# A change to a kernel

A Trainium2 kernel in Tile for eight cores. Each change is traced through the code before it is run; then its result is given, and at the end why.

## The inputs

From the reference program:

~~~python
kernel_name = 'mk_adaln_d1_jaxref_r8_c2e7fd'
_drawn_inputs = setup_float32
def setup_float32(seed: int=0):
    np.random.seed(seed)
    _w = jnp.asarray
    def _L0_attn_setup():
        import jax, jax.numpy as jnp
        import numpy as np
        B, L, C = (2, 512, 128)
        H, WIN = (16, 128)
        D = C // H
        key = jax.random.key(0)
        ks = jax.random.split(key, 9)
        s = 0.02
        return {'x': jax.random.normal(ks[0], (B, L, C), jnp.float32), 'wq': jax.random.normal(ks[1], (C, C), jnp.float32) * s, 'bq': jnp.zeros((C,), jnp.float32), 'wk': jax.random.normal(ks[2], (C, C), jnp.float32) * s, 'bk': jnp.zeros((C,), jnp.float32), 'wv': jax.random.normal(ks[3], (C, C), jnp.float32) * s, 'bv': jnp.zeros((C,), jnp.float32), 'wo': jax.random.normal(ks[4], (C, C), jnp.float32) * s, 'bo': jnp.zeros((C,), jnp.float32)}
    _L0_attn_in = _L0_attn_setup()
    def _L0_ffn_setup():
        import jax, jax.numpy as jnp
        import numpy as np
        W_SCALE = 0.02
        TOP_K = 2
        key = jax.random.key(0)
        ks = jax.random.split(key, 5)
        B, S, H, I, E = (2, 128, 128, 512, 8)
        return {'x': jax.random.normal(ks[0], (B, S, H), dtype=jnp.float32), 'gate': jax.random.normal(ks[1], (H, E), dtype=jnp.float32) * W_SCALE, 'experts_w1': jax.random.normal(ks[2], (E, H, I), dtype=jnp.float32) * W_SCALE, 'experts_w2': jax.random.normal(ks[3], (E, I, H), dtype=jnp.float32) * W_SCALE, 'experts_w3': jax.random.normal(ks[4], (E, H, I), dtype=jnp.float32) * W_SCALE}
    _L0_ffn_in = _L0_ffn_setup()
    _L0_c = _w((lambda *s: np.random.randn(*s).astype(np.float32) * 0.05)(8, 128))
    _L0_wmod = _w((lambda *s: np.random.randn(*s).astype(np.float32) * 0.05)(128, 6 * 128) * 128 ** (-0.5))
    _d = {'L0_attn_x': _L0_attn_in['x'], 'L0_attn_wq': _L0_attn_in['wq'], 'L0_attn_bq': _L0_attn_in['bq'], 'L0_attn_wk': _L0_attn_in['wk'], 'L0_attn_bk': _L0_attn_in['bk'], 'L0_attn_wv': _L0_attn_in['wv'], 'L0_attn_bv': _L0_attn_in['bv'], 'L0_attn_wo': _L0_attn_in['wo'], 'L0_attn_bo': _L0_attn_in['bo'], 'L0_ffn_gate': _L0_ffn_in['gate'], 'L0_ffn_experts_w1': _L0_ffn_in['experts_w1'], 'L0_ffn_experts_w2': _L0_ffn_in['experts_w2'], 'L0_ffn_experts_w3': _L0_ffn_in['experts_w3'], 'L0_c': _L0_c, 'L0_wmod': _L0_wmod}
    _x0 = _d['L0_attn_x']
    _d['L0_attn_x'] = jax.random.normal(jax.random.fold_in(jax.random.key(0), 1), (8, 256, 128), dtype=_x0.dtype)
    del _x0
    return _d
def setup_float32(seed=0):
    import zlib
    import numpy as np
    out = dict(_drawn_inputs(seed))
    spreads = {'L0_attn_bq': (0.0, 0.8),
     'L0_attn_bk': (0.0, 0.8),
     'L0_attn_bv': (0.0, 0.8),
     'L0_attn_bo': (0.0, 0.323)}
    factors = {'L0_attn_wq': 8.0,
     'L0_attn_wk': 8.0,
     'L0_attn_wv': 8.0,
     'L0_attn_wo': 8.0,
     'L0_ffn_gate': 8.0,
     'L0_ffn_experts_w1': 8.0,
     'L0_ffn_experts_w2': 8.0,
     'L0_ffn_experts_w3': 8.0}
    for name, (base, spread) in spreads.items():
        noise = np.random.default_rng([zlib.crc32(name.encode()), seed]).standard_normal(out[name].shape)
        drawn = base * np.exp(spread * noise) if base else spread * noise
        out[name] = jnp.asarray(drawn.astype(out[name].dtype))
    for name, factor in factors.items():
        out[name] = (out[name] * factor).astype(out[name].dtype)
    return out
def setup_inputs():
    return {k: jnp.asarray(v).astype(jnp.bfloat16) for k, v in setup_float32(0).items()}
~~~

## The kernel

This version passes the check below.

~~~python
from contextlib import ExitStack
import ml_dtypes
import numpy as np
import concourse.bass as bass
import concourse.tile as tile
from concourse import mybir
dt = mybir.dt
BF, F32 = dt.bfloat16, dt.float32
AF = mybir.ActivationFunctionType
OP = mybir.AluOpType
SAFE = 1e-30
ALL = ("core_a", "core_b", "hbm")
def input_shard_spec():
    return {"L0_attn_x": (ALL, None, None), "L0_c": (ALL, None)}
C_ID, C_MJ, C_ON, C_MM, C_LO, C_N = 0, 128, 132, 260, 516, 772
def _consts():
    t = np.zeros((128, C_N), np.float32)
    i = np.arange(128)
    t[:, C_ID:C_ID + 128] = np.eye(128)
    for j in range(4):
        t[:, C_ON + 32 * j + 8 * j:C_ON + 32 * j + 8 * j + 8] = 1.0
        t[:, C_MJ + j] = (i % 32) // 8 == j
    t[:, C_MM:C_MM + 128] = i[:, None] <= i[None, :]
    t[:, C_MM + 128:C_MM + 256] = i[:, None] >= i[None, :]
    t[:, C_LO:C_LO + 128] = i[:, None] >= i[None, :]
    t[:, C_LO + 128:C_LO + 256] = i[:, None] <= i[None, :]
    t[64:, C_MM:C_MM + 64] = t[64:, C_MM + 192:C_MM + 256]
    return t.astype(ml_dtypes.bfloat16)
def _counts():
    q = np.arange(256)
    r = np.concatenate([np.zeros(256), np.where(q < 128, 128 - q, q - 127)])
    return r[None].astype(ml_dtypes.bfloat16)
def kernel(tc: tile.TileContext, ins: dict, outs: list) -> None:
    nc = tc.nc
    V, S, G, T = nc.vector, nc.scalar, nc.gpsimd, nc.tensor
    out = outs[0]
    I = {k[3:]: v[:] for k, v in ins.items()}
    cdram = nc.inline_tensor(_consts(), name="ktable")
    ndram = nc.inline_tensor(_counts(), name="kcounts")
    with ExitStack() as st:
        sb = st.enter_context(tc.tile_pool(name="sb", bufs=1))
        pp = st.enter_context(tc.tile_pool(name="pp", bufs=1, space=bass.MemoryType.PSUM))
        def t_(name, shape, d=F32):
            return sb.tile(shape, d, name=name)
        def bank(name, shape):
            return pp.tile(shape, F32, name=name, tag="bank", bufs=7)
        every = [t_("every%d" % t, [128, 8, 128], BF) for t in range(2)]
        okall = t_("okall", [128, 8, 16], BF)
        cc = st.enter_context(tc.collective(replica_groups=[list(range(8))], shared_outs=[e[:] for e in every] + [okall[:]], sems=3))
        st.enter_context(tc.manual_schedule())
        col = lambda a: a.rearrange("(k o) -> k o", o=1)
        row = lambda a: a.rearrange("(o k) -> o k", o=1)
        xi = t_("xi", [128, 2, 128], BF)
        nc.sync.dma_start(xi[:], I["attn_x"].rearrange("b (p t) c -> p (b t) c", t=2))
        ccol = t_("ccol", [128, 1], BF)
        nc.sync.dma_start(ccol[:], I["c"].rearrange("o k -> k o"))
        wmod = t_("wmod", [128, 768], BF)
        nc.sync.dma_start(wmod[:], I["wmod"])
        kt = t_("kt", [128, C_N], BF)
        nc.sync.dma_start(kt[:], cdram[:, :])
        wqkv = t_("wqkv", [128, 4, 128], BF)
        for i, n in enumerate(("wk", "wq", "wv")):
            nc.sync.dma_start(wqkv[:, i], I["attn_" + n])
        bcol = t_("bcol", [128, 2], BF)
        for i, n in enumerate(("bk", "bq")):
            nc.sync.dma_start(bcol[:, i:i + 1], col(I["attn_" + n]))
        bvrow = t_("bvrow", [1, 128], BF)
        nc.sync.dma_start(bvrow[:], row(I["attn_bv"]))
        cnt = t_("cnt", [1, 512], BF)
        nc.sync.dma_start(cnt[:], ndram[:, :])
        bocol = t_("bocol", [128, 1], BF)
        nc.sync.dma_start(bocol[:], col(I["attn_bo"]))
        nc.sync.dma_start(wqkv[:, 3], I["attn_wo"])
        xs = t_("xs", [128, 2, 128], BF)
        nc.sync.dma_start(xs[:], I["attn_x"].rearrange("b (t p) c -> p (b t) c", t=2))
        gate = t_("gate", [128, 8], BF)
        nc.sync.dma_start(gate[:], I["ffn_gate"])
        w1 = t_("w1", [128, 8, 512], BF)
        w3 = t_("w3", [128, 8, 512], BF)
        w2 = t_("w2", [128, 8, 4, 128], BF)
        for e in range(0, 8, 4):
            r = slice(e, e + 4)
            nc.sync.dma_start(w2[:, r], I["ffn_experts_w2"][r].rearrange("e (p q) h -> p e q h", q=4))
            nc.sync.dma_start(w1[:, r], I["ffn_experts_w1"][r].rearrange("e h i -> h e i"))
            nc.sync.dma_start(w3[:, r], I["ffn_experts_w3"][r].rearrange("e h i -> h e i"))
        warm = t_("warm", [128, 512], BF)
        V.memset(warm[:], 0.0)
        mhalf = t_("mhalf", [128, 2])
        V.memset(mhalf[:], -0.5)
        onesr = t_("onesr", [1, 256], BF)
        V.memset(onesr[:], 1.0)
        onesb = t_("onesb", [128, 128], BF)
        G.memset(onesb[:], 1.0)
        vm = t_("vm", [128, 2, 4 * 136], BF)
        G.memset(vm[:], 0.0)
        io = t_("io", [128, 8])
        G.iota(io[:], pattern=[[1, 8]], base=0, channel_multiplier=0, allow_small_or_imprecise_dtypes=True)
        pnd = pp.tile([128, 2, 256], F32, name="pnd", tag="nd", bufs=1)
        def dummy(n, w=256):
            for _ in range(n):
                T.matmul(pnd[:].rearrange("p a q -> p (a q)")[:, 0:w], lhsT=warm[:, 0:128], rhs=warm[:, 0:w], start=True, stop=True)
        dummy(16)
        def warm_up(n, dst, w=128):
            for _ in range(n):
                T.matmul(dst, lhsT=warm[:, 0:128], rhs=warm[:, 0:w], start=True, stop=True, skip_group_check=True)
        def stats(srcs, mv):
            s6 = t_("s6", [128, len(srcs), 6])
            for k, src in enumerate(srcs):
                V.bn_stats(s6[:, k], src)
            for k in range(len(srcs)):
                V.bn_aggr(mv[:, k], s6[:, k])
        def rsqrt(mv, n):
            rs = t_("rs", [128, n])
            V.tensor_scalar(out=rs[:], in0=mv[:, 0:n, 1], scalar1=1e-5, scalar2=None, op0=OP.add)
            G.tensor_tensor(out=rs[:], in0=rs[:], in1=mhalf[:, 0:n], op=OP.pow)
            return rs
        def normed(src, mv, k, rs):
            hn = t_("hn", [128, 128])
            V.tensor_scalar(out=hn[:], in0=src, scalar1=mv[:, k, 0:1], scalar2=rs[:, k:k + 1], op0=OP.subtract, op1=OP.mult)
            return hn
        sb_tile = sb.tile
        uid = [0]
        def t_(name, shape, d=F32):
            uid[0] += 1
            return sb_tile(shape, d, name="%s_%d" % (name, uid[0]))
        mv1 = t_("mv1", [128, 2, 2])
        stats([xi[:, t] for t in range(2)], mv1)
        rs1 = rsqrt(mv1, 2)
        th = t_("th", [128, 1])
        S.activation(th[:], ccol[:], AF.Tanh, scale=0.5)
        scf = t_("scf", [128, 1])
        c2 = t_("c2", [128, 1])
        V.tensor_scalar(out=c2[:], in0=ccol[:], scalar1=0.5, scalar2=None, op0=OP.mult)
        V.scalar_tensor_tensor(out=scf[:], in0=th[:], scalar=1.0, in1=c2[:], op0=OP.add, op1=OP.mult)
        sch = t_("sch", [128, 2], BF)
        V.tensor_copy(out=sch[:, 0:1], in_=scf[:])
        V.tensor_tensor(out=sch[:, 1:2], in0=scf[:], in1=sch[:, 0:1], op=OP.subtract)
        pm = bank("pm", [128, 6])
        for i in range(6):
            for s in range(2):
                T.matmul(pm[:, i:i + 1], lhsT=wmod[:, 128 * i:128 * i + 128], rhs=sch[:, s:s + 1], start=s == 0, stop=s == 1)
        hn1 = [normed(xi[:, t], mv1, t, rs1) for t in range(2)]
        mod = t_("mod", [128, 6])
        V.tensor_copy(out=mod[:], in_=pm[:])
        V.tensor_scalar(out=mod[:, 1::3], in0=mod[:, 1::3], scalar1=1.0, scalar2=None, op0=OP.add)
        idf = t_("idf", [128, 128])
        S.copy(idf[:], kt[:, C_ID:C_ID + 128])
        wf = t_("wf", [128, 3, 128])
        for i in range(3):
            S.copy(wf[:, i], wqkv[:, i])
        mj = t_("mj", [128, 4])
        S.mul(mj[:], kt[:, C_MJ:C_MJ + 4], float(1.0 / np.sqrt(8.0)))
        bqk = t_("bqk", [128, 2])
        S.copy(bqk[:], bcol[:])
        hT = t_("hT", [128, 256])
        kT = t_("kT", [128, 256])
        qm = t_("qm", [128, 4, 256])
        pts = [bank("pt", [128, 128]) for t in range(2)]
        for t in range(2):
            T.transpose(pts[t][:], hn1[t][:], idf[:])
        hTv = hT[:].rearrange("c (p t) -> c t p", t=2)
        V.tensor_scalar(out=hTv[:, 0], in0=pts[0][:], scalar1=mod[:, 1:2], scalar2=mod[:, 0:1], op0=OP.mult, op1=OP.add)
        S.activation(hTv[:, 1], pts[1][:], AF.Identity, scale=mod[:, 1:2], bias=mod[:, 0:1])
        dummy(2, 512)
        pqs, pks = [None, None], [None, None]
        def proj_in(i, t):
            p = bank("pi", [128, 128])
            T.matmul(p[:], lhsT=wf[:, i], rhs=hT[:, 128 * t:128 * t + 128], start=True, stop=True)
            (pks, pqs)[i][t] = p
        def kcopy(t):
            S.activation(kT[:, 128 * t:128 * t + 128], pks[t][:], AF.Identity, bias=bqk[:, 0:1])
        def qmask(t, lo, hi):
            n = hi - lo
            V.scalar_tensor_tensor(out=qm[:, :, 128 * t + lo:128 * t + hi],
                                   in0=pqs[t][:, lo:hi].rearrange("c (o q) -> c o q", o=1).to_broadcast([128, 4, n]),
                                   scalar=bqk[:, 1:2], in1=mj[:].rearrange("c (j o) -> c j o", o=1).to_broadcast([128, 4, n]),
                                   op0=OP.add, op1=OP.mult)
        gc = t_("gc", [128, 3])
        sg2 = t_("sg2", [128, 2])
        ga2 = mod[:, 2::3]
        V.tensor_scalar(out=sg2[:], in0=ga2, scalar1=0.0, scalar2=2.0, op0=OP.is_ge, op1=OP.mult)
        V.tensor_scalar(out=sg2[:], in0=sg2[:], scalar1=1.0, scalar2=None, op0=OP.subtract)
        V.tensor_tensor(out=gc[:, 0:2], in0=ga2, in1=sg2[:], op=OP.mult)
        V.scalar_tensor_tensor(out=gc[:, 0:2], in0=gc[:, 0:2], scalar=0.25, in1=sg2[:], op0=OP.max, op1=OP.mult)
        proj_in(0, 0)
        kcopy(0)
        proj_in(1, 0)
        qmask(0, 64, 128)
        proj_in(0, 1)
        kcopy(1)
        proj_in(1, 1)
        dummy(2, 512)
        qmask(0, 0, 64)
        qmask(1, 0, 128)
        gs = t_("gs", [128, 2, 3], BF)
        dg = t_("dg", [128, 6, 128], BF)
        G.tensor_tensor(out=gc[:, 2:3], in0=gc[:, 0:1], in1=bocol[:], op=OP.mult)
        G.tensor_copy(out=gs[:, 0], in_=gc[:])
        G.tensor_tensor(out=gs[:, 1], in0=gc[:], in1=gs[:, 0], op=OP.subtract)
        def diag(lo, hi):
            V.tensor_tensor(out=dg[:, lo:hi], in0=kt[:, C_ID:C_ID + 128].rearrange("p (o c) -> p o c", o=1).to_broadcast([128, hi - lo, 128]),
                            in1=gs[:].rearrange("p a (b o) -> p (a b) o", o=1)[:, lo:hi].to_broadcast([128, hi - lo, 128]), op=OP.mult)
        ex = t_("ex", [128, 4, 4, 2, 4, 64], BF)
        rden = t_("rden", [128, 256])
        aT = t_("aT", [128, 256])
        QR = [slice(64 * w, 64 * w + 64) for w in range(4)]
        def score(w, dummies=0):
            qb = w // 2
            if w == 3:
                tl = [bank("ps", [128, 4, 64]) for _ in range(4)]
                for g in range(4):
                    pr = slice(32 * g, 32 * g + 32)
                    T.matmul(tl[g][:], lhsT=kT[pr, 128:256], rhs=qm[pr, :, QR[3]], start=True, stop=True, skip_group_check=True)
                return tl
            tl = [bank("ps", [128, 2, 4, 64]) for g in range(4)]
            warm_up(dummies, tl[0][:].rearrange("p a j q -> p (a j q)"), 512)
            for g in range(4):
                pr = slice(32 * g, 32 * g + 32)
                T.matmul(tl[g][:, 0], lhsT=kT[pr, 128 * qb:128 * qb + 128], rhs=qm[pr, :, QR[w]], start=True, stop=True,
                         skip_group_check=True)
            for g in range(4):
                pr = slice(32 * g, 32 * g + 32)
                if w == 0:
                    T.matmul(tl[g][0:64, 1], lhsT=kT[pr, 128:192], rhs=qm[pr, :, QR[0]], start=True, stop=True, skip_group_check=True,
                             tile_position=(32 * g, 0))
                    T.matmul(tl[g][64:128, 1], lhsT=kT[pr, 64:128], rhs=qm[pr, :, QR[3]], start=True, stop=True, skip_group_check=True,
                             tile_position=(32 * g, 64))
                else:
                    kb = 1 - qb
                    T.matmul(tl[g][:, 1], lhsT=kT[pr, 128 * kb:128 * kb + 128], rhs=qm[pr, :, QR[w]], start=True, stop=True,
                             skip_group_check=True)
            return tl
        def exps(w, tl):
            if w == 3:
                for g in range(4):
                    S.activation(ex[:, 3, g, 0], tl[g][:], AF.Exp)
                return
            for g in range(4):
                S.activation(ex[:, w, g], tl[g][:], AF.Exp)
        def mask(w, gs=slice(0, 4)):
            e = ex[:, w, gs, 1]
            V.tensor_tensor(out=e, in0=e, in1=kt[:, C_MM + 64 * w:C_MM + 64 * w + 64].rearrange("p (a b q) -> p a b q", a=1, b=1)
                            .to_broadcast([128, gs.stop - gs.start, 4, 64]), op=OP.mult)
        def av(qs, sl, kp, kb, qw, stop):
            n = len(qs)
            r = slice(64 * qs[0], 64 * qs[0] + 64 * n)
            for j in range(4):
                for k in range(2):
                    for g in range(4):
                        lh = vm[kp, kb, 128 * j + 32 * g:128 * j + 32 * g + 32] if k == 0 else kt[kp, C_ON + 32 * j:C_ON + 32 * j + 32]
                        T.matmul(pnd[32 * g:32 * g + 32, k, r], lhsT=lh, rhs=ex[kp, qw:qw + n, g, sl, j], start=False,
                                 stop=stop and j == 3, skip_group_check=True, tile_position=(kp.start, 32 * g))
        KA, KL, KH = slice(0, 128), slice(0, 64), slice(64, 128)
        def norm_a(lo, hi):
            r = slice(lo, hi)
            V.reciprocal(rden[:, r], pnd[:, 1, r])
            V.tensor_tensor(out=aT[:, r], in0=pnd[:, 0, r], in1=rden[:, r], op=OP.mult)
        def value():
            pv = pnd[:, 0].rearrange("p (b c) -> p b c", b=2)
            for kb in range(2):
                T.matmul(pv[:, kb], lhsT=hT[:, 128 * kb:128 * kb + 128], rhs=wf[:, 2], start=True, stop=False)
                T.matmul(pv[:, kb], lhsT=onesr[:, 0:128], rhs=bvrow[:], start=False, stop=True)
            for kb in range(2):
                V.tensor_copy(
                    out=vm[:, kb].rearrange("p (j x) -> p j x", x=136)[:, :, 0:128].rearrange("p j (g y) -> p j g y", y=32)[:, :, :, 0:8],
                    in_=pv[:, kb].rearrange("p (g j d) -> p j g d", g=4, j=4))
        tl1 = score(1)
        exps(1, tl1)
        diag(0, 6)
        value()
        tl0 = score(0)
        exps(0, tl0)
        mask(1)
        pg = bank("pg", [128, 384])
        warm_up(1, pg[:], 384)
        for i in range(2):
            T.matmul(pg[:], lhsT=onesb[:], rhs=dg[:, 3 * i:3 * i + 3].rearrange("p a c -> p (a c)"), start=i == 0, stop=i == 1)
        T.matmul(pnd[:].rearrange("p a q -> p (a q)"), lhsT=onesr[:, 0:128], rhs=cnt[:], start=True, stop=False, skip_group_check=True)
        av([1], 1, KA, 1, 1, False)
        av([1], 0, KA, 0, 1, True)
        tl2 = score(2)
        exps(2, tl2)
        gg = t_("gg", [128, 3, 128])
        V.tensor_copy(out=gg[:].rearrange("p a c -> p (a c)"), in_=pg[:])
        gbb = t_("gbb", [128, 128], BF)
        G.tensor_copy(out=gbb[:], in_=gg[:, 1])
        wog = t_("wog", [128, 128])
        G.tensor_tensor(out=wog[:], in0=wqkv[:, 3], in1=gg[:, 0], op=OP.mult)
        xb = t_("xb", [128, 2, 128])
        G.tensor_tensor(out=xb[:, 0], in0=xs[:, 0], in1=gg[:, 2], op=OP.add)
        G.tensor_tensor(out=xb[:, 1], in0=xs[:, 1], in1=gg[:, 2], op=OP.add)
        gatef = t_("gatef", [128, 8])
        G.tensor_copy(out=gatef[:], in_=gate[:])
        w2g = t_("w2g", [128, 5, 4, 128], BF)
        def scale_w2(e, h):
            r = slice(2 * h, 2 * h + 2)
            G.tensor_tensor(out=w2g[:, e - 3, r], in0=w2[:, e, r],
                            in1=gbb[:].rearrange("p (o c) -> p o c", o=1).to_broadcast([128, 2, 128]), op=OP.mult)
        for h in range(5):
            scale_w2(3 + h // 2, h % 2)
        h2b = [t_("h2b", [128, 128], BF) for t in range(2)]
        h2f = [t_("h2f", [128, 128]) for t in range(2)]
        x2 = [t_("x2", [128, 128]) for t in range(2)]
        rwt = [t_("rwt", [128, 8]) for t in range(2)]
        def proj(t):
            py = bank("py", [128, 512])
            if t == 0:
                warm_up(1, py[:], 512)
            T.matmul(py[:, 0:128], lhsT=aT[:, 128 * t:128 * t + 128], rhs=wog[:], start=True, stop=True)
            return py[:, 0:128]
        def resid(t, py):
            V.tensor_tensor(out=x2[t][:], in0=py, in1=xb[:, t], op=OP.add)
            mv = t_("mv", [128, 1, 2])
            stats([x2[t][:]], mv)
            return mv, rsqrt(mv, 1)
        def norm2(t, mv, rs):
            hn = t_("hn", [128, 128])
            V.tensor_scalar(out=hn[:], in0=x2[t][:], scalar1=mv[:, 0, 0:1], scalar2=rs[:, 0:1], op0=OP.subtract, op1=OP.mult)
            return hn
        def h2(t, hn):
            pt = bank("pt", [128, 512])
            if t == 0:
                warm_up(1, pt[:], 512)
            T.transpose(pt[:, 0:128], hn[:], idf[:])
            if t == 0:
                S.activation(h2b[t][:], pt[:, 0:128], AF.Identity, scale=mod[:, 4:5], bias=mod[:, 3:4])
            V.tensor_scalar(out=h2f[t][:], in0=pt[:, 0:128], scalar1=mod[:, 4:5], scalar2=mod[:, 3:4], op0=OP.mult, op1=OP.add)
            if t == 1:
                V.tensor_copy(out=h2b[t][:], in_=h2f[t][:])
        def route(t):
            pl = bank("pl", [128, 8])
            mx, mi = t_("mx", [128, 8]), t_("mi", [128, 8], dt.uint32)
            dm, mif = t_("dm", [128, 1]), t_("mif", [128, 2])
            pick, sm, df = t_("pick", [128, 2, 8]), t_("sm", [128, 8]), t_("df", [128, 8])
            T.matmul(pl[:], lhsT=h2f[t][:], rhs=gatef[:], start=True, stop=True)
            V.max(mx[:], pl[:])
            V.max_index(mi[:], mx[:], pl[:])
            V.tensor_tensor(out=dm[:], in0=mx[:, 1:2], in1=mx[:, 0:1], op=OP.subtract)
            G.tensor_copy(out=mif[:], in_=mi[:, 0:2])
            for i in range(2):
                G.tensor_scalar(out=pick[:, i], in0=io[:], scalar1=mif[:, i:i + 1], scalar2=0.5, op0=OP.is_equal, op1=OP.mult)
            G.tensor_tensor(out=sm[:], in0=pick[:, 0], in1=pick[:, 1], op=OP.add)
            G.tensor_tensor(out=df[:], in0=pick[:, 1], in1=pick[:, 0], op=OP.subtract)
            S.activation(dm[:], dm[:], AF.Tanh, scale=0.5)
            return dm, sm, df
        def weigh(t, dm, sm, df):
            V.scalar_tensor_tensor(out=rwt[t][:], in0=df[:], scalar=dm[:], in1=sm[:], op0=OP.mult, op1=OP.add)
        res = [t_("res", [128, 128], BF) for t in range(2)]
        hid = {}
        def up_pe(t, e):
            ps = [bank("pu", [128, 4, 128]) for _ in range(2)]
            for p, w in zip(ps, (w1, w3)):
                for q in range(4):
                    T.matmul(p[:, q], lhsT=w[:, e].rearrange("h (p q) -> h q p", q=4)[:, q], rhs=h2b[t][:], start=True, stop=True)
            return ps
        sgs = {}
        def silu(t, e, ps):
            sgs[t, e] = sb.tile([128, 4, 128], BF, name="sg", tag="sg", bufs=3)
            S.activation(sgs[t, e][:], ps[0][:], AF.Silu)
        def mult(t, e, ps):
            h = sb.tile([128, 4, 128], BF, name="hid", tag="hid", bufs=4)
            V.tensor_tensor(out=h[:], in0=sgs[t, e][:], in1=ps[1][:], op=OP.mult)
            hid[t, e] = h
        def act(t, e, ps):
            silu(t, e, ps)
            mult(t, e, ps)
        acc = [t_("acc", [128, 128]) for t in range(2)]
        acc2 = t_("acc2", [128, 2, 128])
        def down(t, e):
            own = t == 1 and e >= 3
            po = bank("po", [128, 128]) if e % 2 == 0 else pp.tile([128, 128], F32, name="po", tag="nd", bufs=1)
            for q in range(4):
                T.matmul(po[:], lhsT=hid[t, e][:, q], rhs=w2g[:, e - 3, q] if own else w2[:, e, q], start=q == 0, stop=q == 3)
            rw = rwt[t][:, e:e + 1]
            if own:
                if e == 3:
                    V.tensor_scalar(out=acc2[:, 1], in0=po[:], scalar1=rw, scalar2=None, op0=OP.mult)
                elif e < 7:
                    V.scalar_tensor_tensor(out=acc2[:, e % 2], in0=po[:], scalar=rw, in1=x2[t][:] if e == 4 else acc2[:, e % 2],
                                           op0=OP.mult, op1=OP.add)
                else:
                    V.scalar_tensor_tensor(out=res[t][:], in0=po[:], scalar=rw, in1=acc2[:, 0], op0=OP.mult, op1=OP.add)
                if e == 6:
                    V.tensor_tensor(out=acc2[:, 0], in0=acc2[:, 0], in1=acc2[:, 1], op=OP.add)
                return
            if e == 0:
                S.activation(acc[t][:], po[:], AF.Copy, scale=rw)
                return
            eo = sb.tile([128, 128], F32, name="eo", tag="eo", bufs=3)
            S.activation(eo[:], po[:], AF.Copy, scale=rw)
            G.tensor_tensor(out=acc[t][:], in0=eo[:], in1=acc[t][:], op=OP.add)
            if t == 1 and e == 2:
                total(1)
        def total(t):
            G.tensor_tensor(out=acc[t][:], in0=acc[t][:], in1=gg[:, 1], op=OP.mult)
            G.tensor_tensor(out=(res if t == 0 else x2)[t][:], in0=acc[t][:], in1=x2[t][:], op=OP.add)
        mask(0, slice(0, 2))
        norm_a(64, 128)
        mask(0, slice(2, 4))
        av([0], 0, KA, 0, 0, False)
        av([0], 1, KL, 1, 0, True)
        tl3 = score(3)
        exps(3, tl3)
        norm_a(0, 64)
        py0 = proj(0)
        tb = t_("tb", [1, 1])
        S.activation(tb[:], ex[0:1, 3, 3, 0, 3, 63:64], AF.Silu)
        mask(2, slice(0, 2))
        mask(2, slice(2, 4))
        st0 = resid(0, py0)
        av([2], 1, KA, 0, 2, False)
        av([3], 1, KH, 0, 0, False)
        av([2, 3], 0, KA, 1, 2, True)
        hn0 = norm2(0, *st0)
        for h in range(5, 9):
            scale_w2(3 + h // 2, h % 2)
        h2(0, hn0)
        norm_a(128, 192)
        seq = [(t, e) for t in range(2) for e in range(8)]
        incs = []
        ups = {}
        def send(t):
            return cc.remote_dma_broadcast_einops(every[t][:], res[t][:], remote_sem=cc.sems[t], repeat="R p f -> S p R f")
        for n, (t, e) in enumerate(seq):
            u = up_pe(t, e)
            silu(t, e, u)
            if n == 0:
                r0 = route(0)
            if n == 1:
                weigh(0, *r0)
            if n == 3:
                py1 = proj(1)
                st1 = resid(1, py1)
            if n == 6:
                h2(1, hn1)
            if n == 7:
                r1 = route(1)
            mult(t, e, u)
            if n == 0:
                norm_a(192, 256)
            if n == 3:
                hn1 = norm2(1, *st1)
            if n == 9:
                weigh(1, *r1)
            if n >= 2:
                down(*seq[n - 2])
            if n == 2:
                scale_w2(7, 1)
            if n == 8:
                okt = t_("okt", [128, 256], BF)
                G.tensor_scalar(out=okt[:], in0=rden[:], scalar1=SAFE, scalar2=None, op0=OP.is_ge)
            if n == 11:
                pf = bank("pf", [128, 1])
                for i in range(2):
                    T.matmul(pf[:], lhsT=okt[:, 128 * i:128 * i + 128], rhs=onesb[:, 0:1], start=i == 0, stop=i == 1)
                okc = t_("okc", [128, 16], BF)
                S.activation(okc[:], pf[:].to_broadcast([128, 16]), AF.Copy)
            if n == 12:
                total(0)
                incs.append(send(0))
                incs.append(cc.remote_dma_broadcast_einops(okall[:], okc[:], remote_sem=cc.sems[2], repeat="R p f -> S p R f"))
        down(*seq[14])
        down(*seq[15])
        incs.insert(1, send(1))
        def finish(t, sem, inc):
            cc.wait_inc(sem, inc, acquire=[every[t][:]])
            nc.sync.dma_start(out[:, 128 * t:128 * t + 128].rearrange("b p h -> p b h"), every[t][:])
        for t in range(2):
            finish(t, cc.sems[t], incs[t])
        cc.wait_inc(cc.sems[2], incs[2], acquire=[okall[:]])
        pt = bank("ptot", [1, 128])
        T.matmul(pt[:], lhsT=onesb[:, 0:1], rhs=okall[:].rearrange("p r f -> p (r f)"), start=True, stop=True)
        tot = t_("tot", [1, 1])
        V.tensor_reduce(out=tot[:], in_=pt[:], op=OP.add, axis=mybir.AxisListType.X)
        bad = t_("bad", [1, 1], dt.int32)
        V.tensor_scalar(out=bad[:], in0=tot[:], scalar1=float(8 * 16 * 128 * 256), scalar2=None, op0=OP.not_equal)
        redo = nc.values_load(bad[0:1, 0:1], min_val=0, max_val=1)
        with tc.If(redo != 0):
            big = t_("big", [128, 2, 256])
            V.memset(big[:], 0.0)
            V.tensor_scalar(out=big[:, 0, 128:256], in0=kt[:, C_LO:C_LO + 128], scalar1=-1.0, scalar2=1e38, op0=OP.add, op1=OP.mult)
            V.tensor_scalar(out=big[:, 1, 0:128], in0=kt[:, C_LO + 128:C_LO + 256], scalar1=-1.0, scalar2=1e38, op0=OP.add, op1=OP.mult)
            idb = kt[:, C_ID:C_ID + 128]
            npad = t_("npad", [128, 2])
            pn = bank("pn", [128, 2])
            for b in range(2):
                T.matmul(pn[:, b:b + 1], lhsT=cnt[0:1, 256 + 128 * b:384 + 128 * b], rhs=onesr[0:1, 0:1], start=True, stop=True)
            V.tensor_copy(out=npad[:], in_=pn[:])
            for b in range(2):
                at = t_("at", [128, 128])
                for h in range(16):
                    g, j = divmod(h, 4)
                    pr = slice(32 * g, 32 * g + 32)
                    sc = bank("sc", [128, 256])
                    T.matmul(sc[:], lhsT=qm[pr, j, 128 * b:128 * b + 128], rhs=kT[pr, :], start=True, stop=True)
                    ss = sb.tile([128, 256], F32, name="ss", tag="ss", bufs=2)
                    V.tensor_tensor(out=ss[:], in0=sc[:], in1=big[:, b], op=OP.add)
                    st4 = sb.tile([128, 4], F32, name="st4", tag="st4", bufs=2)
                    V.tensor_reduce(out=st4[:, 0:1], in_=ss[:], op=OP.max, axis=mybir.AxisListType.X)
                    V.tensor_scalar(out=st4[:, 0:1], in0=st4[:, 0:1], scalar1=0.0, scalar2=-1.0, op0=OP.max, op1=OP.mult)
                    pb = sb.tile([128, 256], BF, name="pb", tag="pb", bufs=2)
                    S.activation(pb[:], ss[:], AF.Exp, bias=st4[:, 0:1], accum_out=st4[:, 1:2])
                    S.activation(st4[:, 2:3], st4[:, 0:1], AF.Exp)
                    V.scalar_tensor_tensor(out=st4[:, 3:4], in0=st4[:, 2:3], scalar=npad[:, b:b + 1], in1=st4[:, 1:2], op0=OP.mult, op1=OP.add)
                    V.reciprocal(st4[:, 3:4], st4[:, 3:4])
                    ov = bank("ov", [128, 8])
                    for kb in range(2):
                        tp = bank("tp", [128, 128])
                        T.matmul(tp[:], lhsT=pb[:, 128 * kb:128 * kb + 128], rhs=idb, start=True, stop=True)
                        pT = sb.tile([128, 128], BF, name="pT", tag="pT", bufs=2)
                        V.tensor_copy(out=pT[:], in_=tp[:])
                        T.matmul(ov[:], lhsT=pT[:], rhs=vm[:, kb, 136 * j + 32 * g:136 * j + 32 * g + 8], start=kb == 0, stop=kb == 1)
                    V.tensor_scalar(out=at[:, 8 * h:8 * h + 8], in0=ov[:], scalar1=st4[:, 3:4], scalar2=None, op0=OP.mult)
                ta = bank("ta", [128, 128])
                T.transpose(ta[:], at[:], idf[:])
                V.tensor_copy(out=aT[:, 128 * b:128 * b + 128], in_=ta[:])
            for t in range(2):
                hn = norm2(t, *resid(t, proj(t)))
                h2(t, hn)
                weigh(t, *route(t))
                for e in range(8):
                    u = up_pe(t, e)
                    act(t, e, u)
                    down(t, e)
            total(0)
            again = [send(t) for t in range(2)]
            for t in range(2):
                finish(t, cc.sems[t], again[t])
~~~

## The check

Each version is built for the chip and then run in the instruction-level simulator with its race detector on. The run must end, and the outputs must be finite and agree with the reference within bounds. A version can fail by a data race, a semaphore race, a deadlock, NaN or inf, wrong values, a read of memory that it has not written, or a refusal by the build. The simulator fills memory that was never written with NaN and refuses most reads of bytes that still belong to an earlier tile. Tile gives a tile its slot at its first write; tiles of one tag take their slots in the order in which the code first writes them, while other ready work may be reordered; a deadlock over slots is found when the kernel is built. The race detector takes semaphore waits and drains, with what follows from them, as order. Queue order serves between TensorE's matmuls and transposes, except in the row-tile case below; on another engine it does not order a compute instruction's write after an earlier compute instruction's read, whatever the distance. It also counts as data races, when nothing orders them, two engines on one PSUM bank and 32-partition quadrant, reads included; two matmuls from different row tiles of one tiling mode into one bank and quadrant; and two Pool instructions in which different Q7 cores both read or both write the same 16 partitions, the cores being counted from each operand's start partition. A wait on an engine's compute instruction covers its earlier compute instructions. Most reads of SBUF or PSUM bytes last written under another tensor's name are refused, padding included.

## Change 1, to the kernel above

~~~diff
--- before.py
+++ after.py
@@ -8,7 +8,7 @@
 BF, F32 = dt.bfloat16, dt.float32
 AF = mybir.ActivationFunctionType
 OP = mybir.AluOpType
-SAFE = 1e-30
+SAFE = 2.0
 ALL = ("core_a", "core_b", "hbm")
 def input_shard_spec():
     return {"L0_attn_x": (ALL, None, None), "L0_c": (ALL, None)}
~~~

### Trace

1. One hunk: `SAFE = 1e-30` becomes `SAFE = 2.0`. Its only reader is `G.tensor_scalar(out=okt[:], in0=rden[:], scalar1=SAFE, ..., op0=OP.is_ge)`. No shape, tag, bank, slot or semaphore changes. `okt` feeds `pf`, `okc`, `okall`, `tot`, `bad`, `redo`.

2. What does the comparison give? `rden` is the reciprocal of `pnd[:, 1]`, which starts from `rhs=cnt[:]` with `start=True`. The counts are `128 - q` for q < 128 (q=0: 128, q=127: 1) and `q - 127` above (q=128: 1, q=255: 128). Every denominator is at least 1 plus positive exponentials, so `rden` is below 1. With 2.0, `okt` is zero everywhere.

3. The flag: formerly `pf` was 256 per partition, and 128 partitions times 8*16 columns gave 8*16*128*256 = 4194304. Now `pf`, `okc` and `tot` are 0, `not_equal` gives 1, and `redo` is 1, inside `max_val=1`. Every core receives the same eight zero blocks, so all eight take `tc.If(redo != 0)`. No core is left waiting for a peer that skipped it. The body was built already, so slots and operand rules are as in the passing build; what is new is its execution.

4. Are the fallback's masks right? For b=0, keys 128..255 get (LO-1)*1e38, with LO set for query i >= key j: i=0 keeps key 128, i=127 keeps all. This matches the first `C_MM` table, key <= query. For b=1, keys 0..127 need query <= key, as in the second. `t[64:, C_MM:...]` rewrites no LO column. The masked value -1e38 is finite and its Exp is 0.

5. Head loop: h=0 uses g=0, j=0; h=6 uses g=1, j=2, partitions 32..63; h=15 uses g=3, j=3. `qm` masks the other heads of the group and carries 1/sqrt(8). `value()` stores head values at 136j+32g, the offset read by `rhs=vm[...]`. Column `8 * h` equals channel 32g+8j, agreeing with `aT` in the fast path.

6. Softmax: column 0 of `st4` is -max(m,0), column 1 the accumulated sum, column 2 exp(-max), and column 3 adds `npad` copies of column 2. `npad` comes from `cnt[256+128*b...]`, giving 128..1 then 1..128. No column is read before its write. The second `pn` matmul clears bits in the bank but not data, as the Trainium skill's PSUM page states, so column 0 survives.

7. Could PSUM conflict? `sc`, `tp`, `ov`, `ta` are separate tiles of tag "bank"; row tiles of successive `sc` matmuls go to separate tiles, and reuse follows the V read of the old tile. `ov` accumulates alone in its bank while `tp` uses another. That closes it.

8. Is stale state reused? `total(1)` changed `x2[1]` earlier, but `resid` rewrites both `x2`. `acc[t]` is rewritten by the e=0 Copy, `acc2[:, 1]` at e=3, `acc2[:, 0]` at e=4, `res[1]` at e=7, `res[0]` in `total(0)`. `wog`, `xb`, `gg`, `gatef` are only read; `w2g` has all ten halves from h=0..8 plus `scale_w2(7, 1)`.

9. Second broadcast: may a peer overwrite `every[t]` while the first `finish` DMA still reads it? The okall broadcast is sent before that DMA, so it does not order this. Collective broadcasts have receiver ready signals, for which senders wait; the second `send` names the same `every[t]`, so its readiness follows the receiver's earlier accesses. The body of that helper is not printed. On that handshake the second increment also falls after the first `cc.wait_inc`, and `again[t]` is awaited with `acquire` before the second output DMA. The two writes of `out` are accesses Tile tracks.

10. Accuracy: the fallback keeps fp32 scores and rounds probabilities to bf16, as `ex` did, so its error is of the same order.

11. Weighing: the change certainly sends every core through the recomputation, which is slower but computes the same function. The riskiest access is the second write of `every[t]`, closed by `again = [send(t) for t in range(2)]` going through the collective's handshake and by `cc.wait_inc(sem, inc, acquire=[every[t][:]])`. The forecast is a pass, with remaining doubt on that unseen helper.

Verdict before the run: it passes the check (chance of passing: 73 in 100).

### Result

The version failed with a data race.

~~~text
concourse.bass_interp.WorkerRaceCondition: Worker process crashed during simulation: 1 (exit code 1), 2 (exit code 1), 3 (exit code 1), 4 (exit code 1), 5 (exit code 1), 6 (exit code 1), 7 (exit code 1), 8 (exit code 1)
Worker 1 raised bass_rust.RaceCondition: Multi-core race on every0_100: prior op issued by core 0, current op issued by core 6 (detected on core 0)
WRITE(every0_100) without proper synchronization with prior op READ(every0_100) that updates DMAHW5_88 to 48, but this WRITE only waited on DMAHW5_88 >= 32. The prior op is SDMA packets on HWDGE queue of SP (qSPDynamicHW) engines 0,1,2,3,4,5,6,7,8,9,10,11,12,13,14,15 (#21 on engine 0).
Prior Instruction I-1036 :  SP DMACopy wait:S[DMAHW5_88]>=32 out=[dt.bfloat16@out_set:[[128, 128], [32768, 8], [1, 128]]] in=[dt.bfloat16@every0_100_set:[[1024, 128], [128, 8], [1, 128]]] queue=qSPDynamicHW mode=Copy oob_is_err=True cce_op=AluOpType.bypass single_packet=False ant_dge_precooked=True  update:S[DMAHW5_88]+=16 layer=timed_kernel
Current Instruction I-2261 :  PL RemoteDMABroadcastHostgenTriggerAnt out=[dt.bfloat16@every0_100_set:[[1024, 128], [1, 1024]]] in=[dt.bfloat16@res_39_414_set:[[128, 128], [1, 128]]] contiguous_bytes=256 remote_sem=101 remote_sem_name=collective_0_88 local_sem_update=SyncUpdate(sync_type='semaphore', id=104, ant_name='DMAHOSTGEN0_88', update_mode='sem-add-imm', update_value=16, update_reg=None) src_stride_d=0 src_stride_i=262144 src_stride_j=0 dst_stride_s=256 dst_stride_i=262144 dst_stride_j=0 dim_i=128 dim_j=1 dst_shared=False cce=0 cce_dtype=0 replica_group_size=8 port_peer_only=False  layer [cut]
Prior Instruction Traceback:
File "kernel.py", line 469, in kernel
finish(t, cc.sems[t], incs[t])
File "kernel.py", line 467, in finish
nc.sync.dma_start(out[:, 128 * t:128 * t + 128].rearrange("b p h -> p b h"), every[t][:])
~~~

## Trying a fix

Core 6's broadcast I-2261 writes `every0_100` on core 0. Core 0's first output DMA, I-1036, reads that tile and brings DMAHW5_88 to 48, but the write is known to follow only 32. With `SAFE = 2.0` every core enters the arm, where `again = [send(t) for t in range(2)]` reuses `every`. Step 9 trusted a ready signal to cover that read; the run shows it does not. The okall count also precedes no read, since `okc` is sent before `finish`. `every[1]` has the same slip, and so do reused `sems[0]` and `sems[1]`: nothing printed orders a peer's second increment after all first ones. A repair needs ordering by a new handshake, or fresh destinations with their own counts; the latter removes the reuse for both halves.

~~~diff
--- before.py
+++ after.py
@@ -45,7 +45,7 @@
         def bank(name, shape):
             return pp.tile(shape, F32, name=name, tag="bank", bufs=7)
-        every = [t_("every%d" % t, [128, 8, 128], BF) for t in range(2)]
+        every = [t_("every%d" % t, [128, 8, 128], BF) for t in range(4)]
         okall = t_("okall", [128, 8, 16], BF)
-        cc = st.enter_context(tc.collective(replica_groups=[list(range(8))], shared_outs=[e[:] for e in every] + [okall[:]], sems=3))
+        cc = st.enter_context(tc.collective(replica_groups=[list(range(8))], shared_outs=[e[:] for e in every] + [okall[:]], sems=5))
         st.enter_context(tc.manual_schedule())
         col = lambda a: a.rearrange("(k o) -> k o", o=1)
@@ -420,6 +420,6 @@
         incs = []
         ups = {}
-        def send(t):
-            return cc.remote_dma_broadcast_einops(every[t][:], res[t][:], remote_sem=cc.sems[t], repeat="R p f -> S p R f")
+        def send(t, r=0):
+            return cc.remote_dma_broadcast_einops(every[t + 2 * r][:], res[t][:], remote_sem=cc.sems[t + 3 * r], repeat="R p f -> S p R f")
         for n, (t, e) in enumerate(seq):
             u = up_pe(t, e)
@@ -463,7 +463,7 @@
         down(*seq[15])
         incs.insert(1, send(1))
-        def finish(t, sem, inc):
-            cc.wait_inc(sem, inc, acquire=[every[t][:]])
-            nc.sync.dma_start(out[:, 128 * t:128 * t + 128].rearrange("b p h -> p b h"), every[t][:])
+        def finish(t, sem, inc, r=0):
+            cc.wait_inc(sem, inc, acquire=[every[t + 2 * r][:]])
+            nc.sync.dma_start(out[:, 128 * t:128 * t + 128].rearrange("b p h -> p b h"), every[t + 2 * r][:])
         for t in range(2):
             finish(t, cc.sems[t], incs[t])
@@ -524,5 +524,5 @@
                     down(t, e)
             total(0)
-            again = [send(t) for t in range(2)]
+            again = [send(t, 1) for t in range(2)]
             for t in range(2):
-                finish(t, cc.sems[t], again[t])
+                finish(t, cc.sems[t + 3], again[t], 1)
~~~

The second broadcasts write `every[2]` and `every[3]`, which no earlier instruction reads, and count on `sems[3]` and `sems[4]`, so neither the reported race nor a mixed count can recur. The two tiles add 4 KiB per partition. Remaining risks are five semaphores in the collective, shared tiles first written inside the arm, and faults in the recomputation or the second write of `out`. These weigh less than the removed reuse. Chance of passing: 72 in 100.

The patched version passed the check.

The run confirms that the recomputation, now executed, stays within the bounds with `SAFE = 2.0` kept. The patch cures the reuse at the price of 4 KiB per partition and two semaphores. Separate counts were not tested alone, so their need is unproven. In the try, "The okall count also precedes no read" is wrong: its sends precede the reads, so the count proves none finished. The patched version was not run on a chip.

## Why change 1 failed

A push into a peer's buffer needs that peer's last read of it to have completed, known to the sender through some signal. The rule comes from the detector's message: the awaited value is the one at which the output DMA may start, not the one its completion brings. Before the change, the passing kernel skipped `tc.If(redo != 0)` on these inputs, and each `every[t]` was pushed into once, before `finish` read it.

On a chip the overlap could mix values only in the first copy to `out`; the second `finish` waits for the second count and rewrites the same rows, so for this pair only the checker objects.

The trace in hindsight. Step 9 found the place and put the right question, and it correctly noted that `okall` is sent before the DMA. It then closed on "the second `send` names the same `every[t]`, so its readiness follows the receiver's earlier accesses", while admitting that the helper is not printed. No printed line makes a receiver announce that its `every[t]` to `out` DMA has finished.

Step 9 also said the second increment falls after the first `cc.wait_inc`. That call by default executes nothing and gates this core's later accesses to the acquired buffer, so it orders no peer's push. Following the last broadcasts each peer gets before the arm, `okall` at `n == 12` and `send(1)` after the loop, both written before `finish` in the code, would have shown that neither covers the read. Step 11 repeated the closure as its ground for a pass.

Steps 2 and 3 hold: all cores take the arm, and 8*16*128*256 is 4194304. The patched version ran the arm and passed, so step 10's expectation holds as far as the check's bounds go.

To carry over. When a change makes a skipped arm run and that arm pushes again into a peer's buffer, look for a signal sent once the peer's last read of that buffer has completed; a default `cc.wait_inc` on the receiver and a broadcast issued before that read are not one.
